# A change to a kernel

A Trainium2 kernel in raw Bass. Each change is traced through the code before it is run; then its result is given, and at the end why.

## The inputs

From the reference program:

~~~python
kernel_name = 'mk_decoder_preln_d1_seqx_r8_183c75'
~~~

The reference program's inputs, by name, type and shape:

~~~text
x: float32 [16, 128, 256]
ctx_2048: float32 [16, 128, 256]
L0_attn_Wq: float32 [256, 256]
L0_attn_Wk: float32 [256, 256]
L0_attn_Wv: float32 [256, 256]
L0_attn_Wo: float32 [256, 256]
L0_attn_conv_w: float32 [256, 4]
L0_attn_conv_b: float32 [256]
L0_attn_Wig: float32 [256, 256]
L0_attn_b_ig: float32 [256]
L0_attn_Wog: float32 [256, 256]
L0_attn_b_og: float32 [256]
L0_attn_Wg: float32 [16, 256]
L0_attn_b_g: float32 [16]
L0_attn_gn_w: float32 [256]
L0_attn_gn_b: float32 [256]
L0_attn_mn_w: float32 [256]
L0_attn_mn_b: float32 [256]
L0_xattn_ssm_kernel: float32 [16, 256]
L0_xattn_D: float32 [16]
L0_ffn_router_w: float32 [32, 256]
L0_ffn_w_gate: float32 [32, 128, 256]
L0_ffn_w_up: float32 [32, 128, 256]
L0_ffn_w_down: float32 [32, 256, 128]
~~~

## The kernel

This version passes the check below. Parts that the changes do not touch are left out, as marked.

~~~python
from contextlib import ExitStack
import concourse.bass as bass
from concourse import mybir
ALU = mybir.AluOpType
ACT = mybir.ActivationFunctionType
AX = mybir.AxisListType
F32 = mybir.dt.float32
BF16 = mybir.dt.bfloat16
I32 = mybir.dt.int32
U32 = mybir.dt.uint32
B, T, C = 16, 128, 256
P = 128
NC = C // P
NTOK = B * T
HEADS, HD = 16, 16
KC = 4
XH, XD = 16, 8
NPAIR = XD * (XD + 1) // 2
G = 2
NG = B // G
GT = G * T
E, TOPK, INNER = 32, 4, 128
NSLOT = NTOK * TOPK
NTILE = (NSLOT + E * (P - 1)) // P + 1
NTILE += -NTILE % 8
ELOW = 7
GUW = NC * 2 * INNER
LN_EPS = 1e-5
NB = 8
NR = 4
AHEAD = 2
NZ = 16
RT_SEL, RT_CUM, RT_STEPS = 10, 13, 17
PLAN_DONE = 19
class Signal:
    def __init__(self, sem, per):
        self.sem, self.per = sem, per
    def now(self, g, k=None):
        return (g + 1) * self.per + (self.per if k is None else k)
    def before(self, g, k=None):
        return g * self.per + (self.per if k is None else k)
def pair_offset(s):
    return s * XD - s * (s - 1) // 2
def program(nc, x, ctx_t, w_qk, w_v, w_ig, w_g, w_og, w_o, w_rt, cols, rows, toep, dskip,
            w_gu, w_dn, consts, iotas, out):
    with ExitStack() as stack:
        def sb(name, shape, dt=F32):
            return stack.enter_context(nc.sbuf_tensor(name, shape, dt))
        def sem(name):
            return stack.enter_context(nc.semaphore(name))
        def signal(name, per):
            return Signal(sem(name), per)
        hn_dram = nc.dram_tensor("hn_scratch", [NTOK, C], F32, kind="Internal").ap()
        rows_dram = nc.dram_tensor("rows_scratch", [E * NTOK, 1], F32, kind="Internal").ap()
        z_dram = nc.dram_tensor("z_scratch", [NTILE * P, C], F32, kind="Internal").ap()
        X2 = sb("X2", [P, B, C])
        WQK = sb("WQK", [P, NC, 2 * C])
        WV = sb("WV", [P, NC, C])
        WIG = sb("WIG", [P, NC, C])
        WG = sb("WG", [P, NC, C])
        WOG = sb("WOG", [P, NC, C])
        WO = sb("WO", [P, NC, C])
        WRT = sb("WRT", [P, NC, E])
        COLS = sb("COLS", [P, NC, 10])
        ROWS = sb("ROWS", [P, 2, C])
        TOEP = sb("TOEP", [P, XH, C])
        DSK = sb("DSK", [P, XH])
        CST = sb("CST", [P, 3, P])
        IOT = sb("IOT", [P, 4, P])
        TRI = sb("TRI", [P, 2, P], BF16)
        WDN = sb("WDN", [P, E * C])
        WGU = sb("WGU", [P, E * GUW])
        taken = [ELOW * GUW]
        def high(n):
            first = taken[0]
            taken[0] += n
            return WGU[:, first:first + n]
        PAIRS = NC * G * XH * NPAIR
        YB = sb("YB", [P, 2 * PAIRS])
# ... lines 80 to 88 left out
        def as_tok(f):
            return f.rearrange("p (b c) -> p b c", b=G)
        def as_chan(f):
            return f.rearrange("p (c t) -> p c t", c=NC)
        xn, y, sg, v, kv, ksq_f, qsq_f, qn, ig = (high(G * C) for _ in range(9))
        bt, gam, og, qw, qb = (high(G * C) for _ in range(5))
        mem, msq, o, yo, xq = (high(G * C) for _ in range(5))
        qT, cv, hn, hT = (high(G * C) for _ in range(4))
        def per_head(f):
            return f.rearrange("p (r d) -> p r d", d=HD)
# ... lines 99 to 111 left out
        d3 = sb("d3", [P, G * HEADS])
# ... lines 113 to 115 left out
        r3 = sb("r3", [P, G * HEADS])
# ... lines 117 to 123 left out
        ixf = sb("ixf", [P, G, TOPK])
        wsum = sb("wsum", [P, 2, G])
        WT = sb("WT", [P, B, TOPK])
        OH = sb("OH", [P, B, TOPK * E], BF16)
# ... lines 128 to 130 left out
        posr = sb("posr", [P, B, TOPK])
        place_f = sb("place_f", [P, G, TOPK])
        place = sb("place", [P, G * TOPK], U32)
        number = sb("number", [P, G * TOPK])
# ... lines 135 to 137 left out
        OH_Q = OH[:, :, :].rearrange("p b (k e) -> p (b k) e", k=TOPK)
# ... lines 139 to 150 left out
        GIDX = plan_f[:, NTILE:2 * NTILE].bitcast(I32)
        slot_f = plan_f[:, 3 * NTILE:3 * NTILE + B * TOPK]
        SLOT = sb("SLOT", [P, B * TOPK], U32)
        gcol = sb("gcol", [P, NB], U32)
        def ybuf(k):
            return YB[:, k * C:(k + 1) * C]
# ... lines 157 to 162 left out
        pA, pB, pC = (stack.enter_context(nc.psum_tensor(n, [P, 1024], F32)) for n in ("pA", "pB", "pC"))
        pY = stack.enter_context(nc.psum_tensor("pY", [P, 2, 512], F32))
        pV, pK = pA[:, 0:512], pA[:, 512:]
# ... lines 166 to 169 left out
        WDN_E = WDN[:, :].rearrange("p (e n) -> p e n", n=C)
        WGU_E = WGU[:, :].rearrange("p (q n) -> p q n", n=2 * INNER)
# ... lines 172 to 178 left out
        CONVB, BIG, BG, BOG, GNW, GNB = range(KC, KC + 6)
# ... lines 180 to 193 left out
        sig_y = signal("sig_y", 1)
        xc_ready = signal("xc_ready", 1)
# ... lines 196 to 198 left out
        v_out = signal("v_out", 1)
# ... lines 200 to 205 left out
        kv_step = signal("kv_step", 1)
# ... lines 207 to 225 left out
        o_step = signal("o_step", 7)
        osq = signal("osq", 1)
        ovar = signal("ovar", 1)
        d3_ready = signal("d3_ready", 1)
        r3_ready = signal("r3_ready", 1)
        o_tr = signal("o_tr", 1)
        oT_out = signal("oT_out", 2)
        gated = signal("gated", 1)
# ... lines 234 to 241 left out
        prods = signal("prods", 2 * XD - 1)
# ... lines 243 to 251 left out
        rt = signal("rt", RT_STEPS)
# ... lines 253 to 262 left out
        numbers_out = sem("numbers_out")
        numbered = signal("numbered", 1)
# ... lines 265 to 283 left out
        def _(sp):
# ... lines 285 to 295 left out
            def load_group(g):
                sp.wait_ge(x_in.sem, x_in.now(g - 1))
                sp.nop(nofuse=True)
                sp.dma_start(X2[:, bass.ds(G * g, G), :],
                             x[bass.ds(G * g, G)].rearrange("b t c -> t b c")).then_inc(x_in.sem, 16)
                sp.wait_ge(ctx_in.sem, ctx_in.now(g - 1))
                sp.wait_ge(pairs.sem, pairs.now(g - 1))
                sp.nop(nofuse=True)
                sp.dma_start(ctx_f[:], ctx_t[bass.ds(g, 1)].rearrange("g p n -> (g p) n"))\
                    .then_inc(ctx_in.sem, 16)
            def store_hn(g):
                sp.wait_ge(h_ready.sem, h_ready.now(g))
                sp.wait_ge(hn_stored.sem, hn_stored.before(g))
                sp.nop(nofuse=True)
                sp.dma_start(hn_dram[bass.ds(GT * g, GT), :].rearrange("(b t) c -> t b c", t=T), as_tok(hn))\
                    .then_inc(hn_stored.sem, 16)
            load_group(1)
            sp.wait_ge(zero_set, 1)
            sp.dma_start(rows_dram.rearrange("(p n) o -> p (n o)", p=P), prod_f[:, 0:E * NTOK // P])\
                .then_inc(rows_zero, 16)
            load_group(2)
            sp.dma_start(WGU[:, 0:ELOW * GUW], w_gu[:, 0:ELOW * GUW]).then_inc(gu_in, 16)
            sp.dma_start(WDN[:, :], w_dn).then_inc(gu_in, 16)
            with sp.Fori(3, NG) as g:
                load_group(g)
                store_hn(g - 3)
            for g in range(NG - 3, NG - 1):
                store_hn(g)
            last = NG - 1
            sp.wait_ge(redd.sem, redd.now(last))
            sp.wait_ge(y2_tr.sem, y2_tr.now(last))
            sp.wait_ge(lg_mm.sem, lg_mm.now(last))
            store_hn(last)
            sp.wait_ge(hn_stored.sem, hn_stored.now(last))
            sp.dma_start(WGU[:, ELOW * GUW:], w_gu[:, ELOW * GUW:]).then_inc(high_in, 16)
            with sp.Fori(0, NTILE // NR) as i:
                for u in range(NR):
                    sp.wait_ge(res_ready, NR * i + u + 1 + AHEAD)
                    sp.nop(nofuse=True)
                    sp.dma_start(z_dram[bass.ds(P * (NR * i + u), P), :], res[u]).then_inc(z_stored[u], 16)
            for n in range(B):
                sp.wait_ge(comb, TOPK * (n + 1))
                sp.dma_start(out[n], X2[:, n, :]).then_inc(out_stored, 16)
            sp.wait_ge(out_stored, 16 * B)
        @block.gpsimd
        def _(pool):
            for s in (numbered, *factor, qw_ready, qb_ready, gam_ready, pairs):
                pool.sem_inc(s.sem, s.per)
            pool.memset(half[:], -0.5).then_inc(half_set, 1)
            pool.memset(xnT[:, :, :, 0:KC - 1], 0.0).then_inc(half_set, 1)
            pool.wait_ge(half_set, 2)
            def norm_factors(g, i):
                f = factor[i]
                pool.wait_ge(aggr[i].sem, aggr[i].now(g))
                pool.wait_ge(normed[i].sem, normed[i].before(g))
                pool.nop(nofuse=True)
                nc.gpsimd.tensor_scalar(rs[:, i, :], mv[:, i, :, 1], LN_EPS, None, ALU.add).then_inc(f.sem, 1)
                nc.gpsimd.tensor_scalar(nmean[:, i, :], mv[:, i, :, 0], -1.0, None, ALU.mult).then_inc(f.sem, 1)
                pool.wait_ge(f.sem, f.now(g, 2))
                pool.nop(nofuse=True)
                nc.gpsimd.tensor_tensor(rstd[:, i, :], rs[:, i, :], half[:, 0:G], ALU.pow).then_inc(f.sem, 1)
                pool.wait_ge(f.sem, f.now(g, 3))
                pool.nop(nofuse=True)
                nc.gpsimd.tensor_tensor(nmr[:, i, :], nmean[:, i, :], rstd[:, i, :], ALU.mult).then_inc(f.sem, 1)
            def body(i, one, two, three, four):
                g, g2, g3, g4 = i, i - 1, i - 2, i - 3
                if one:
                    norm_factors(g, 0)
                if two:
                    pool.wait_ge(ctx_in.sem, ctx_in.now(g2))
                    pool.wait_ge(y_mm.sem, y_mm.before(g2))
                    pool.nop(nofuse=True)
                    for s in range(XD):
                        n, off = XD - s, pair_offset(s)
                        nc.gpsimd.tensor_tensor(kvp[:, :, off:off + n], ctxm[:, :, 0:n], ctxm[:, :, s:XD],
                                                ALU.mult).then_inc(pairs.sem, 1)
                if four:
                    pool.wait_ge(rows_zero, 16)
                    pool.wait_ge(rt.sem, rt.now(g4))
                    pool.nop(nofuse=True)
                    for q in range(G * TOPK):
                        pool.indirect_dma_start(out=rows_dram,
                                                out_offset=bass.IndirectOffsetOnAxis(place[:, q:q + 1], 0),
                                                in_=number[:, q:q + 1], in_offset=None).then_inc(numbers_out, 16)
                if one:
                    pool.wait_ge(gam_out.sem, gam_out.now(g))
                    pool.nop(nofuse=True)
                    pool.memset(gam.rearrange("p (q t) -> p q t", t=T)[:, :, 0:1], 0.0).then_inc(gam_ready.sem, 1)
                    pool.wait_ge(const_in[3], 16 * 3)
                    pool.wait_ge(qn_ready.sem, qn_ready.now(g))
                    pool.wait_ge(o_step.sem, o_step.before(g, 3))
                    pool.nop(nofuse=True)
                    nc.gpsimd.tensor_tensor(as_tok(qw), as_tok(qn), ROWS[:, 0:1, :].to_broadcast([P, G, C]),
                                            ALU.mult).then_inc(qw_ready.sem, 1)
                if three:
                    norm_factors(g3, 2)
                if two:
                    norm_factors(g2, 1)
                if one:
                    nc.gpsimd.tensor_tensor(as_tok(qb), as_tok(qn), ROWS[:, 1:2, :].to_broadcast([P, G, C]),
                                            ALU.mult).then_inc(qb_ready.sem, 1)
                if four:
                    pool.wait_ge(numbers_out, 16 * G * TOPK * (g4 + 1))
                    pool.nop(nofuse=True)
                    pool.sem_inc(numbered.sem, 1)
            body(0, True, False, False, False)
            body(1, True, True, False, False)
            body(2, True, True, True, False)
            with pool.Fori(3, NG) as i:
                body(i, True, True, True, True)
            body(NG, False, True, True, True)
            body(NG + 1, False, False, True, True)
            body(NG + 2, False, False, False, True)
            pool.wait_ge(plan, 11)
            pool.indirect_dma_start(out=tile_rows, out_offset=None,
                                    in_=rows_dram.rearrange("(t p) o -> t (p o)", p=P),
                                    in_offset=bass.IndirectOffsetOnAxis(first[:, 0:1], 0)).then_inc(rows_in, 16)
            def gather(t, u):
                pool.wait_ge(gcol_ready, t + 1)
                pool.nop(nofuse=True)
                pool.indirect_dma_start(out=xg[u], out_offset=None, in_=hn_dram,
                                        in_offset=bass.IndirectOffsetOnAxis(gcol[:, u:u + 1], 0))\
                    .then_inc(gathered[u], 16)
            pool.wait_ge(hn_stored.sem, hn_stored.now(NG - 1))
            for u in range(NB):
                gather(u, u)
            with pool.Fori(0, NTILE // NB - 1) as i:
                for u in range(NB):
                    pool.wait_ge(xg_tr, NB * i + u + 1)
                    gather(NB * i + u + NB, u)
            for i in range(NR):
                pool.wait_ge(z_stored[i], 16 * (NTILE // NR))
            for q in range(B * TOPK):
                if q >= NZ:
                    pool.wait_ge(comb, q - NZ + 1)
                pool.indirect_dma_start(out=z_buf[q % NZ], out_offset=None, in_=z_dram,
                                        in_offset=bass.IndirectOffsetOnAxis(SLOT[:, q:q + 1], 0))\
                    .then_inc(z_in[q % NZ], 16)
        @block.tensor
        def _(pe):
            for s in (xn_tr, v_mm, k_mm, q_mm, ig_mm, gam_mm, kv_tr, og_mm, mem_tr, o_tr, wo_mm, q2_tr,
                      y_mm, y2_tr, h_tr, lg_mm, rank_mm):
                pe.sem_inc(s.sem, s.per)
            for s in (gu_mm, hid_tr, dn_mm):
                pe.sem_inc(s, AHEAD)
            def transposed(src, dst, signal_):
                for c in range(NC):
                    for b in range(G):
                        last = nc.tensor.transpose(as_chan(dst)[:, c, b * T:(b + 1) * T],
                                                   as_tok(src)[:, b, c * P:(c + 1) * P], ident)
                last.then_inc(signal_.sem, 1)
            def by_channel(dst, w, rhs, signal_):
                for c in range(NC):
                    for k in range(NC):
                        last = nc.tensor.matmul(as_chan(dst)[:, c, :], w[:, k, c * P:(c + 1) * P],
                                                as_chan(rhs)[:, k, :], start=(k == 0), stop=(k == NC - 1))
                last.then_inc(signal_.sem, 1)
            def by_token(dst, lhs, w, signal_):
                for b in range(G):
                    for k in range(NC):
                        last = nc.tensor.matmul(as_tok(dst)[:, b, :], lhs(k, b), w[:, k, :],
                                                start=(k == 0), stop=(k == NC - 1))
                last.then_inc(signal_.sem, 1)
            def toeplitz(g, twos):
                for w in twos:
                    pe.wait_ge(y_out.sem, y_out.now(g, w - 1))
                    for h in (2 * w, 2 * w + 1):
                        for lc in range(NC):
                            for mc in range(lc + 1):
                                last = nc.tensor.matmul(
                                    pY[:, w % 2, 0:Y2].rearrange("p (c b h n) -> p c b h n", c=NC, b=G, h=2)
                                    [:, lc, :, h % 2, :],
                                    TOEP[:, h, (lc - mc) * P:(lc - mc + 1) * P], kvp_h[:, mc, :, h, :],
                                    start=(mc == 0), stop=(mc == lc))
                    last.then_inc(y_mm.sem, 1)
            def body(i, one, two, three, four):
                g, g2, g3, g4 = i, i - 1, i - 2, i - 3
                def feature(k, b):
                    return xnT[:, k, b, KC - 1:]
                if two:
                    pe.wait_ge(mem_ready.sem, mem_ready.now(g2))
                    pe.wait_ge(x1_ready.sem, x1_ready.before(g2))
                    for b in range(G):
                        for c in range(NC):
# ... lines 480 to 483 left out
                if one:
                    pe.wait_ge(const_in[0], 16 * 2)
                    pe.wait_ge(xn_ready.sem, xn_ready.now(g))
                    pe.wait_ge(bt_ready.sem, bt_ready.before(g))
                    transposed(xn, pX, xn_tr)
                    pe.wait_ge(const_in[1], 16 * 2)
                    pe.wait_ge(half_set, 2)
                    pe.wait_ge(xnT_ready.sem, xnT_ready.now(g))
                    pe.wait_ge(ig_ready.sem, ig_ready.before(g))
                    by_token(pV, feature, WV[:, :, :], v_mm)
                    pe.wait_ge(gam_out.sem, gam_out.before(g))
                    by_token(pK, feature, WQK[:, :, C:2 * C], k_mm)
                    pe.wait_ge(og_ready.sem, og_ready.before(g))
                    if four:
                        pe.wait_ge(rt.sem, rt.now(g4, 2))
                    by_token(pQ, feature, WQK[:, :, 0:C], q_mm)
                if four:
                    pe.wait_ge(toep_ready, 2)
                    pe.wait_ge(rt.sem, rt.now(g4, RT_SEL))
                    for b in range(G):
                        bank = ranks[:, b * E:(b + 1) * E]
# ... lines 505 to 507 left out
                        last = nc.tensor.matmul(bank, TRI[:, 1, :], cum[:, :], start=False, stop=True)
                    last.then_inc(rank_mm.sem, 1)
                if two:
                    pe.wait_ge(toep_ready, 1)
                    pe.wait_ge(pairs.sem, pairs.now(g2))
                    toeplitz(g2, range(4))
                    pe.wait_ge(o_step.sem, o_step.now(g2))
                    pe.wait_ge(q2T_ready.sem, q2T_ready.before(g2))
                    transposed(o, pT, o_tr)
                if one:
# ... lines 518 to 524 left out
                if three:
                    pe.wait_ge(redd.sem, redd.now(g3))
                    if two:
                        pe.wait_ge(oT_out.sem, oT_out.now(g2))
# ... lines 529 to 537 left out
                if one:
                    pe.wait_ge(kv_ready.sem, kv_ready.now(g))
                    if four:
                        pe.wait_ge(rt.sem, rt.now(g4, RT_CUM + 1))
                    transposed(kv, pX, kv_tr)
                if two:
# ... lines 544 to 547 left out
                if three:
                    pe.wait_ge(h_ready.sem, h_ready.now(g3))
                    pe.wait_ge(x2_ready.sem, x2_ready.now(g3))
                    transposed(hn, pT, h_tr)
                if two:
# ... lines 553 to 555 left out
                if three:
                    pe.wait_ge(hT_ready.sem, hT_ready.now(g3))
                if two:
                    transposed(xq, pT, q2_tr)
# ... lines 560 to 575 left out
            body(NG + 2, False, False, False, True)
            pe.wait_ge(rt.sem, rt.now(NG - 1, RT_CUM))
            nc.tensor.matmul(pB[0:E, 0:1], cum[:, :], TRI[:, 1, 0:1], start=True, stop=True).then_inc(cnt_mm, 1)
            pe.wait_ge(plan, 6)
            nc.tensor.matmul(pA[:, 0:E], ntb[:, :], tri_lt, start=True, stop=True)
# ... lines 581 to 588 left out
            def rows_T(u):
                for k in range(NC):
                    last = nc.tensor.transpose(pA[:, (u % 2) * 512 + k * P:(u % 2) * 512 + (k + 1) * P],
                                               xg[u % NB][:, k * P:(k + 1) * P], ident)
                last.then_inc(xg_tr, 1)
            def gate_up(t, u, e):
                pe.wait_ge(xgT_ready, t + 1 + AHEAD)
                pe.wait_ge(hid_ready, t + 1)
                for k in range(NC):
                    last = nc.tensor.matmul(pB[:, (u % 2) * 512:(u % 2) * 512 + 2 * INNER],
                                            xgT[u % 2][:, k * P:(k + 1) * P], WGU_E[:, bass.ds(e * NC + k, 1), :],
                                            start=(k == 0), stop=(k == NC - 1))
                last.then_inc(gu_mm, 1)
            def hidden_T(t, u):
                pe.wait_ge(hid_ready, t + 1 + AHEAD)
                nc.tensor.transpose(pY[:, u % 2, 0:P], hid[u % 2], ident).then_inc(hid_tr, 1)
            def down(t, u, e):
                pe.wait_ge(hidT_ready, t + 1 + AHEAD)
                pe.wait_ge(res_ready, t + 1)
                nc.tensor.matmul(pC[:, (u % 2) * 512:(u % 2) * 512 + C], hidT[u % 2],
                                 WDN_E[:, bass.ds(e, 1), :], start=True, stop=True).then_inc(dn_mm, 1)
            def experts_of(t, n):
                _, e = nc.values_load_multi_w_load_instructions(
                    etile[0:1, bass.ds(t, n)], engines=(mybir.EngineType.PE,), min_val=0, max_val=E - 1,
                    skip_runtime_bounds_check_because="the plan clamps them")
                return e
# ... lines 615 to 645 left out
        def _(act):
# ... lines 647 to 653 left out
            def evict_y(g, twos):
                for w in twos:
                    act.wait_ge(y_mm.sem, y_mm.now(g, w + 1))
                    nc.scalar.activation(y_heads[:, :, 2 * w * NPAIR:2 * (w + 1) * NPAIR],
                                         pY[:, w % 2, 0:Y2].rearrange("p (q m) -> p q m", q=NC * G),
                                         ACT.Copy).then_inc(y_out.sem, 1)
            def normalize(g, dst, i):
                act.wait_ge(factor[i].sem, factor[i].now(g))
                act.nop(nofuse=True)
                for b in range(G):
                    last = nc.scalar.activation(as_tok(dst)[:, b, :], X2[:, bass.ds(G * g + b, 1), :]
                                                .rearrange("p b c -> p (b c)"), ACT.Identity,
                                                scale=rstd[:, i, b:b + 1], bias=nmr[:, i, b:b + 1])
                last.then_inc(normed[i].sem, 1)
            def gate_out(g, mm, src, dst, bias, ready):
                act.wait_ge(mm.sem, mm.now(g))
                for c in range(NC):
                    nc.scalar.activation(as_chan(dst)[:, c, :], as_chan(src)[:, c, :], ACT.Sigmoid,
                                         bias=COLS[:, c, bias:bias + 1]).then_inc(ready.sem, 1)
            def body(i, one, two, three, four):
                g, g2, g3, g4 = i, i - 1, i - 2, i - 3
                if two:
                    act.wait_ge(mem_tr.sem, mem_tr.now(g2))
                    nc.scalar.activation(msq, pM, ACT.Square).then_inc(memsq.sem, 1)
                if four:
                    act.wait_ge(rt.sem, rt.now(g4, 2))
                    nc.scalar.activation(pe_[:], lg[:], ACT.Exp).then_inc(ex_ready.sem, 1)
                if one:
# ... lines 682 to 685 left out
                if one:
                    act.wait_ge(const_in[0], 16 * 2)
                    act.wait_ge(xn_tr.sem, xn_tr.now(g))
                    act.wait_ge(conv.sem, conv.before(g))
                    act.wait_ge(og_mm.sem, og_mm.before(g))
                    for c in range(NC):
                        nc.scalar.activation(xnT[:, c, :, KC - 1:],
# ... lines 693 to 713 left out
                if two:
                    if three:
                        act.wait_ge(prods.sem, prods.now(g3))
                    evict_y(g2, (0, 1))
                if one:
# ... lines 719 to 734 left out
                if three:
                    act.wait_ge(hn_stored.sem, hn_stored.before(g3))
                    normalize(g3, hn, 2)
                if two:
# ... lines 739 to 745 left out
                if three:
                    act.wait_ge(h_tr.sem, h_tr.now(g3))
                    nc.scalar.activation(hT, pT, ACT.Copy).then_inc(hT_ready.sem, 1)
                if two:
# ... lines 750 to 760 left out
            def rows_out(t, u):
                act.wait_ge(xg_tr, t + 1)
                act.wait_ge(gu_mm, t + 1)
                nc.scalar.activation(xgT[u % 2], pA[:, (u % 2) * 512:(u % 2) * 512 + C], ACT.Copy)\
                    .then_inc(xgT_ready, 1)
            def gate(t, u):
                act.wait_ge(gu_mm, t + 1 + AHEAD)
                act.wait_ge(hid_ready, t + 1)
                nc.scalar.activation(act_g[u % 2], pB[:, (u % 2) * 512:(u % 2) * 512 + INNER], ACT.Silu)\
                    .then_inc(silu_ready, 1)
# ... lines 771 to 781 left out
        def _(dve):
# ... lines 783 to 788 left out
            nc.vector.memset(eps[:], LN_EPS).then_inc(eps_set, 1)
            nc.vector.memset(prod_f[:, 0:E * NTOK // P], 0.0).then_inc(zero_set, 1)
            nc.vector.memset(cum[:], 0.0).then_inc(plan, 1)
            nc.vector.memset(TRI[:, 1, :], 1.0).then_inc(plan, 1)
            def x2_of(g, b=None):
                return X2[:, bass.ds(G * g, G), :] if b is None else \
                    X2[:, bass.ds(G * g + b, 1), :].rearrange("p b c -> p (b c)")
            def statistics(g, i):
                dve.wait_ge(factor[i].sem, factor[i].before(g))
                dve.nop(nofuse=True)
                for b in range(G):
                    nc.vector.bn_stats(st[:, i, b, :], x2_of(g, b)).then_inc(stats[i].sem, 1)
                dve.wait_ge(stats[i].sem, stats[i].now(g))
                dve.nop(nofuse=True)
                for b in range(G):
                    nc.vector.bn_aggr(mv[:, i, b, :], st[:, i, b, :]).then_inc(aggr[i].sem, 1)
            qTq = qT.rearrange("p (q i) -> p q i", i=XD)
            def products(g, first, last):
                for s in range(first, last):
                    n, off = XD - s, pair_offset(s)
                    nc.vector.tensor_tensor(prod[:, :, s * XD:s * XD + n * (XD + 1) - XD:XD + 1],
                                            yq[:, :, off:off + n], qTq[:, :, 0:n], ALU.mult).then_inc(prods.sem, 1)
                    if s:
                        nc.vector.tensor_tensor(prod[:, :, s:s + n * (XD + 1) - XD:XD + 1],
                                                yq[:, :, off:off + n], qTq[:, :, s:XD], ALU.mult)\
                            .then_inc(prods.sem, 1)
            def sum_products(g, lc):
                n = G * C // NC
                nc.vector.tensor_reduce(cv[:, lc * n:(lc + 1) * n],
                                        prod_f[:, lc * n * XD:(lc + 1) * n * XD].rearrange("p (r i) -> p r i", i=XD),
                                        AX.X, ALU.add).then_inc(redd.sem, 1)
            def bc(f, n):
                return f.rearrange("p (b o) -> p b o", o=1).to_broadcast([P, G, n])
            def small(f):
                return f.rearrange("p (r o) -> p r o", o=1).to_broadcast([P, G * HEADS, HD])
            def body(i, one, two, three, four):
                g, g2, g3, g4 = i, i - 1, i - 2, i - 3
                done = [0]
                def rt_step(ins):
                    done[0] += 1
                    ins.then_inc(rt.sem, 1)
                def rt_wait():
                    dve.wait_ge(rt.sem, rt.now(g4, done[0]))
                    dve.nop(nofuse=True)
                if two:
                    dve.wait_ge(gam_ready.sem, gam_ready.now(g2))
                    dve.wait_ge(bt_ready.sem, bt_ready.now(g2))
                    dve.wait_ge(mem_tr.sem, mem_tr.before(g2))
                    for c in range(NC):
                        nc.vector.tensor_tensor_scan(as_chan(mem)[:, c, :], as_chan(gam)[:, c, :],
# ... lines 839 to 843 left out
                if four:
                    dve.wait_ge(lg_mm.sem, lg_mm.now(g4))
                    logits = logits_f.rearrange("p (b e) -> p b e", b=G)
                    dve.nop(nofuse=True)
                    rt_step(nc.vector.tensor_reduce(lmax[:], logits, AX.X, ALU.max))
                if four:
                    rt_wait()
                    rt_step(nc.vector.tensor_tensor(lg[:], logits, bc(lmax[:, :], E), ALU.subtract))
                if three:
                    if not four:
                        dve.wait_ge(rows_zero, 16)
                    dve.wait_ge(q2T_ready.sem, q2T_ready.now(g3))
                    dve.wait_ge(y_out.sem, y_out.now(g3))
                    dve.wait_ge(redd.sem, redd.before(g3))
                    products(g3, 0, 3)
                if two:
                    dve.wait_ge(memsq.sem, memsq.now(g2))
                    nc.vector.tensor_reduce(s2[:], per_head(msq), AX.X, ALU.add).then_inc(memvar.sem, 1)
                if four:
                    dve.wait_ge(ex_ready.sem, ex_ready.now(g4))
                    dve.nop(nofuse=True)
                    rt_step(nc.vector.tensor_reduce(psm[:, 0, :], pe_[:], AX.X, ALU.add))
                if two and not three and one:
# ... lines 867 to 871 left out
                    last.then_inc(toep_ready, 1)
                    nc.vector.tensor_copy(TRI[:, 0, :], IOT[:, 3, :]).then_inc(toep_ready, 1)
                if three:
                    products(g3, 3, 4)
                if four:
                    rt_wait()
                    rt_step(nc.vector.reciprocal(psm[:, 1, :], psm[:, 0, :]))
                if three:
                    products(g3, 4, 5)
                if four:
                    rt_wait()
                    rt_step(nc.vector.tensor_tensor(pr[:], pe_[:], bc(psm[:, 1, :], E), ALU.mult))
                if two:
                    dve.wait_ge(d2_ready.sem, d2_ready.now(g2))
                    nc.vector.reciprocal(r2[:], d2[:]).then_inc(r2_ready.sem, 1)
                if four:
                    rt_wait()
                    for b in range(G - 1):
                        nc.vector.max(m8[:, b, :], pr[:, b, :])
# ... lines 891 to 895 left out
                if four:
                    rt_wait()
                    for b in range(G - 1):
                        nc.vector.max_index(ix[:, b, :], m8[:, b, :], pr[:, b, :])
                    rt_step(nc.vector.max_index(ix[:, G - 1, :], m8[:, G - 1, :], pr[:, G - 1, :]))
                if two:
                    dve.wait_ge(qw_ready.sem, qw_ready.now(g2))
                    dve.wait_ge(o_step.sem, o_step.now(g2, 1))
                    nc.vector.tensor_tensor(o, o, qw, ALU.mult).then_inc(o_step.sem, 1)
                if four:
                    rt_wait()
                    rt_step(nc.vector.tensor_copy(ixf[:], ix[:, :, 0:TOPK]))
                if two:
                    dve.wait_ge(qb_ready.sem, qb_ready.now(g2))
                    dve.wait_ge(o_step.sem, o_step.now(g2, 2))
                    nc.vector.tensor_tensor(o, o, qb, ALU.add).then_inc(o_step.sem, 1)
                if four:
                    oh_g = OH[:, bass.ds(G * g4, G), :]
                    rt_wait()
                    rt_step(nc.vector.tensor_tensor(
                        oh_g.rearrange("p b (k e) -> p (b k) e", k=TOPK),
                        IOT[:, 0:1, 0:E].to_broadcast([P, G * TOPK, E]),
                        ixf[:, :, :].rearrange("p b (k o) -> p (b k) o", o=1).to_broadcast([P, G * TOPK, E]),
                        ALU.is_equal))
                if two:
                    dve.wait_ge(o_step.sem, o_step.now(g2, 3))
                    nc.vector.tensor_reduce(mu[:], per_head(o), AX.X, ALU.add).then_inc(o_step.sem, 1)
                if four:
                    rt_wait()
                    with nc.allow_low_precision("zeros and ones"):
                        rt_step(nc.vector.tensor_reduce(sel[:], oh_g.rearrange("p b (k e) -> p b e k", k=TOPK),
                                                        AX.X, ALU.add))
                    assert done[0] == RT_SEL
                if two:
                    dve.wait_ge(o_step.sem, o_step.now(g2, 4))
                    nc.vector.tensor_scalar(mu[:], mu[:], 1.0 / HD, None, ALU.mult).then_inc(o_step.sem, 1)
                if three:
                    products(g3, 5, 6)
                if two:
                    dve.wait_ge(o_step.sem, o_step.now(g2, 5))
                    nc.vector.tensor_tensor(per_head(o), per_head(o), small(mu[:, :]), ALU.subtract)\
                        .then_inc(o_step.sem, 1)
                if one:
                    for j in range(1, KC):
                        for c in range(NC):
                            if j == 1:
                                dve.wait_ge(tap0.sem, tap0.now(g, c + 1))
                            else:
                                dve.wait_ge(conv.sem, conv.now(g, 2 * (j - 1) - 1 + c))
                            yc = as_chan(y)[:, c, :].rearrange("p (b t) -> p b t", b=G)
                            nc.vector.scalar_tensor_tensor(yc, xnT[:, c, :, KC - 1 - j:KC - 1 - j + T],
                                                           COLS[:, c, KC - 1 - j:KC - j], yc, ALU.mult, ALU.add)\
                                .then_inc(conv.sem, 1)
                if two:
                    dve.wait_ge(osq.sem, osq.now(g2))
                    nc.vector.tensor_reduce(s3[:], per_head(msq), AX.X, ALU.add).then_inc(ovar.sem, 1)
                if three:
                    products(g3, 6, XD)
                if four:
                    rt_wait()
                    with nc.allow_low_precision("counts up to 16"):
                        nc.vector.tensor_reduce(selg[:], sel[:, :, :].rearrange("p b e -> p e b"), AX.X, ALU.add)
                    rt_step(nc.vector.tensor_reduce(wsum[:, 0, :], m8[:, :, 0:TOPK], AX.X, ALU.add))
                if one:
                    dve.wait_ge(ksq.sem, ksq.now(g))
                    nc.vector.tensor_reduce(ss[:, G * HEADS:], per_head(ksq_f), AX.X, ALU.add)\
                        .then_inc(ssum.sem, 1)
                    dve.wait_ge(qsq.sem, qsq.now(g))
                    nc.vector.tensor_reduce(ss[:, 0:G * HEADS], per_head(qsq_f), AX.X, ALU.add)\
                        .then_inc(ssum.sem, 1)
                    dve.wait_ge(ssum.sem, ssum.now(g))
                    nc.vector.tensor_scalar(ss[:], ss[:], 1e-24, None, ALU.max).then_inc(ssmax.sem, 1)
                if four:
                    rt_wait()
                    rt_step(nc.vector.reciprocal(wsum[:, 1, :], wsum[:, 0, :]))
                if four:
                    rt_wait()
                    nc.vector.tensor_tensor(WT[:, bass.ds(G * g4, G), :], m8[:, :, 0:TOPK],
                                            bc(wsum[:, 1, :], TOPK), ALU.mult)
                    dve.wait_ge(rank_mm.sem, rank_mm.now(g4))
                    rt_step(nc.vector.tensor_tensor(cum[:, :], cum[:, :], selg[:, :], ALU.add))
                    assert done[0] == RT_CUM
                if four:
                    rt_wait()
                    rt_step(nc.vector.tensor_tensor(
                        tmp_oh[:, :].rearrange("p (b k e) -> p b k e", b=G, k=TOPK),
                        ranks.rearrange("p (b o e) -> p b o e", b=G, o=1).to_broadcast([P, G, TOPK, E]),
                        oh_g.rearrange("p b (k e) -> p b k e", k=TOPK), ALU.mult))
                if four:
                    rt_wait()
                    rt_step(nc.vector.tensor_reduce(posr[:, bass.ds(G * g4, G), :],
                                                    tmp_oh[:, :].rearrange("p (b k e) -> p b k e", b=G, k=TOPK),
                                                    AX.X, ALU.add))
                    rt_wait()
                    rt_step(nc.vector.scalar_tensor_tensor(place_f[:], ixf[:], float(NTOK),
                                                           posr[:, bass.ds(G * g4, G), :], ALU.mult, ALU.add))
                    rt_wait()
                    dve.wait_ge(numbered.sem, numbered.before(g4))
                    dve.nop(nofuse=True)
                    nc.vector.tensor_copy(number[:], IOT[:, 1, bass.ds(G * TOPK * g4, G * TOPK)])
                    rt_step(nc.vector.tensor_copy(place[:], place_f[:, :, :].rearrange("p b k -> p (b k)")))
                    assert done[0] == RT_STEPS
                if three:
                    dve.wait_ge(prods.sem, prods.now(g3))
                    sum_products(g3, 0)
                if two:
                    dve.wait_ge(d3_ready.sem, d3_ready.now(g2))
                    nc.vector.reciprocal(r3[:], d3[:]).then_inc(r3_ready.sem, 1)
                    dve.wait_ge(r3_ready.sem, r3_ready.now(g2))
                    nc.vector.tensor_tensor(per_head(o), per_head(o), small(r3[:, :]), ALU.mult)\
                        .then_inc(o_step.sem, 1)
                if one:
                    dve.wait_ge(sig_y.sem, sig_y.now(g))
                    nc.vector.tensor_tensor(y, y, sg, ALU.mult).then_inc(xc_ready.sem, 1)
                    dve.wait_ge(v_out.sem, v_out.now(g))
                    nc.vector.tensor_tensor(kv, pK, v, ALU.mult).then_inc(kv_step.sem, 1)
                if three:
                    sum_products(g3, 1)
                if two:
                    dve.wait_ge(oT_out.sem, oT_out.now(g2))
                    nc.vector.tensor_tensor(yo, yo, og, ALU.mult).then_inc(gated.sem, 1)
                if one:
                    dve.wait_ge(nqk_ready.sem, nqk_ready.now(g))
                    nc.vector.reciprocal(rqk[:], nqk[:]).then_inc(rqk_ready.sem, 1)
                    dve.wait_ge(kv_step.sem, kv_step.now(g))
                    dve.wait_ge(rqk_ready.sem, rqk_ready.now(g))
                    nc.vector.tensor_tensor(per_head(kv), per_head(kv), small(rqk[:, G * HEADS:]), ALU.mult)\
                        .then_inc(kv_ready.sem, 1)
                    dve.wait_ge(qb_ready.sem, qb_ready.before(g))
                    nc.vector.tensor_tensor(per_head(qn), per_head(pQ), small(rqk[:, 0:G * HEADS]), ALU.mult)\
                        .then_inc(qn_ready.sem, 1)
                if three:
                    dve.wait_ge(y2_tr.sem, y2_tr.now(g3))
                    nc.vector.tensor_tensor(x2_of(g3), as_tok(pT), x2_of(g3), ALU.add).then_inc(x2_ready.sem, 1)
                if three:
                    dve.wait_ge(x2_ready.sem, x2_ready.now(g3))
                    statistics(g3, 2)
                if two:
                    dve.wait_ge(wo_mm.sem, wo_mm.now(g2))
                    nc.vector.tensor_tensor(x2_of(g2), as_tok(pM), x2_of(g2), ALU.add).then_inc(x1_ready.sem, 1)
                    dve.wait_ge(x1_ready.sem, x1_ready.now(g2))
                    statistics(g2, 1)
                if one:
                    dve.wait_ge(kv_tr.sem, kv_tr.now(g))
                    dve.wait_ge(ig_ready.sem, ig_ready.now(g))
                    dve.wait_ge(mem_ready.sem, mem_ready.before(g))
                    nc.vector.tensor_tensor(bt, pX, ig, ALU.mult).then_inc(bt_ready.sem, 1)
            body(0, True, False, False, False)
            body(1, True, True, False, False)
            body(2, True, True, True, False)
            with dve.Fori(3, NG) as i:
                body(i, True, True, True, True)
            body(NG, False, True, True, True)
            body(NG + 1, False, False, True, True)
            body(NG + 2, False, False, False, True)
            def step(ins, value):
                ins.then_inc(plan, 1)
                dve.wait_ge(plan, value)
            dve.wait_ge(cnt_mm, 1)
            step(nc.vector.tensor_scalar(nti[:, 0:1], pB[0:E, 0:1], float(P - 1), None, ALU.add), 3)
            step(nc.vector.tensor_scalar(nti[:, 1:2], nti[:, 0:1], 7, None, ALU.arith_shift_right), 4)
            step(nc.vector.tensor_copy(ntf[:], nti[:, 1:2]), 5)
            step(nc.vector.tensor_copy(ntb[:], ntf[:, 0:1].to_broadcast([E, P])), 6)
            dve.wait_ge(start_mm, 1)
            step(nc.vector.tensor_scalar(over, IOT[0:E, 0, 0:NTILE], pA[0:E, 512:513], None, ALU.is_ge), 7)
            step(nc.vector.tensor_copy(start[:], pA[:, 0:E]), 8)
            dve.wait_ge(etile_mm, 1)
            step(nc.vector.scalar_tensor_tensor(first_f[:, 0:1], pB[0:NTILE, 0:1], float(NTOK // P), part,
                                                ALU.mult, ALU.add), 9)
            step(nc.vector.tensor_tensor(first_f[:, 1:2], first_f[:, 0:1], pB[0:NTILE, 1:2], ALU.subtract), 10)
            step(nc.vector.tensor_scalar(first[:], first_f[:, 1:2], float(E * NTOK // P - 1), None, ALU.min), 11)
            step(nc.vector.tensor_scalar(etile[:, 0:NTILE], pB[0:1, 512:512 + NTILE], float(E - 1), None,
                                         ALU.min), 12)
            step(nc.vector.tensor_tensor(oh_prod, OH[:, :, :].rearrange("p b (k e) -> p (b k) e", k=TOPK),
                                         start[:, :].rearrange("p (o e) -> p o e", o=1)
                                         .to_broadcast([P, B * TOPK, E]), ALU.mult), 13)
            step(nc.vector.tensor_reduce(starts[:], oh_prod, AX.X, ALU.add), 14)
            step(nc.vector.scalar_tensor_tensor(slot_f, starts[:], float(P),
                                                posr[:, :, :].rearrange("p b k -> p (b k)"),
                                                ALU.mult, ALU.add), 15)
            step(nc.vector.tensor_copy(SLOT[:], slot_f), 16)
            dve.wait_ge(rows_tr, 1)
            step(nc.vector.tensor_scalar(row1, pA[:, 0:NTILE], -1.0, 0.0, ALU.add, ALU.max), 17)
            step(nc.vector.tensor_copy(GIDX, row1), 18)
            step(nc.vector.tensor_scalar(GIDX, GIDX, 2, None, ALU.arith_shift_right), PLAN_DONE)
            def gather_column(t, u):
                nc.vector.tensor_copy(gcol[:, u:u + 1], GIDX[:, bass.ds(t, 1)].bitcast(U32)).then_inc(gcol_ready, 1)
            for u in range(NB):
                gather_column(u, u)
            def result_out(t, u, i):
                if i is not None:
                    dve.wait_ge(z_stored[u % NR], 16 * (NB // NR) * i + 16 * (u // NR))
                dve.wait_ge(dn_mm, t + 1 + AHEAD)
                nc.vector.tensor_copy(res[u % NR], pC[:, (u % 2) * 512:(u % 2) * 512 + C]).then_inc(res_ready, 1)
            def hidden(t, u, i, first=False):
                dve.wait_ge(silu_ready, t + 1 + AHEAD)
                dve.wait_ge(hid_tr, t + 1)
                nc.vector.tensor_tensor(hid[u % 2], act_g[u % 2],
                                        pB[:, (u % 2) * 512 + INNER:(u % 2) * 512 + 2 * INNER], ALU.mult)\
                    .then_inc(hid_ready, 1)
                if not first:
                    result_out(t - 1, (u - 1) % NB, i if u or i is None else i - 1)
                dve.wait_ge(hid_tr, t + 1 + AHEAD)
                dve.wait_ge(dn_mm, t + 1)
                nc.vector.tensor_copy(hidT[u % 2], pY[:, u % 2, 0:P]).then_inc(hidT_ready, 1)
# ... lines 1101 to 1122 left out
_OUTS = [((B, T, C), "float32")]
def kernel(**inputs):
# ... lines 1125 to 1130 left out
    def chunked(w):
        return np.ascontiguousarray(w.reshape(NC, P, -1).transpose(1, 0, 2))
# ... lines 1133 to 1152 left out
    before = np.arange(E)[:, None] < np.arange(E)[None, :]
# ... lines 1154 to 1166 left out
    for name, v in data.items():
        v = np.ascontiguousarray(v)
        arrays[f"in_{name}"] = v
        args.append(nc.dram_tensor(f"in_{name}", v.shape, mb.dt.from_np(v.dtype), kind="ExternalInput").ap())
    args.append(nc.dram_tensor("out_0", _OUTS[0][0], mb.dt.from_np(np.dtype("float32")), kind="ExternalOutput").ap())
# ... lines 1172 to 1175 left out
~~~

## The check

Each version is built for the chip and then run in the instruction-level simulator with its race detector on. The run must end, and the outputs must be finite and agree with the reference within bounds. A version can fail by a data race, a semaphore race, a deadlock, NaN or inf, wrong values, a read of memory that it has not written, or a refusal by the build. The simulator fills memory that was never written with NaN and refuses most reads of bytes that still belong to an earlier tile. The race detector takes semaphore waits and drains, with what follows from them, as order. Queue order serves between TensorE's matmuls and transposes, except in the row-tile case below; on another engine it does not order a compute instruction's write after an earlier compute instruction's read, whatever the distance. It also counts as data races, when nothing orders them, two engines on one PSUM bank and 32-partition quadrant, reads included; two matmuls from different row tiles of one tiling mode into one bank and quadrant; and two Pool instructions in which different Q7 cores both read or both write the same 16 partitions, the cores being counted from each operand's start partition. A wait on an engine's compute instruction covers its earlier compute instructions. Most reads of SBUF or PSUM bytes last written under another tensor's name are refused, padding included.

## Change 1, to the kernel above

~~~diff
--- before.py
+++ after.py
@@ -357,8 +357,8 @@
                 pool.wait_ge(f.sem, f.now(g, 3))
                 pool.nop(nofuse=True)
                 nc.gpsimd.tensor_tensor(nmr[:, i, :], nmean[:, i, :], rstd[:, i, :], ALU.mult).then_inc(f.sem, 1)
-            def body(i, one, two, three, four):
-                g, g2, g3, g4 = i, i - 1, i - 2, i - 3
+            def body(i, one, two, three, five):
+                g, g2, g3, g5 = i, i - 1, i - 2, i - 4
                 if one:
                     norm_factors(g, 0)
                 if two:
@@ -369,9 +369,9 @@
                         n, off = XD - s, pair_offset(s)
                         nc.gpsimd.tensor_tensor(kvp[:, :, off:off + n], ctxm[:, :, 0:n], ctxm[:, :, s:XD],
                                                 ALU.mult).then_inc(pairs.sem, 1)
-                if four:
+                if five:
                     pool.wait_ge(rows_zero, 16)
-                    pool.wait_ge(rt.sem, rt.now(g4))
+                    pool.wait_ge(rt.sem, rt.now(g5))
                     pool.nop(nofuse=True)
                     for q in range(G * TOPK):
                         pool.indirect_dma_start(out=rows_dram,
@@ -394,18 +394,20 @@
                 if one:
                     nc.gpsimd.tensor_tensor(as_tok(qb), as_tok(qn), ROWS[:, 1:2, :].to_broadcast([P, G, C]),
                                             ALU.mult).then_inc(qb_ready.sem, 1)
-                if four:
-                    pool.wait_ge(numbers_out, 16 * G * TOPK * (g4 + 1))
+                if five:
+                    pool.wait_ge(numbers_out, 16 * G * TOPK * (g5 + 1))
                     pool.nop(nofuse=True)
                     pool.sem_inc(numbered.sem, 1)
             body(0, True, False, False, False)
             body(1, True, True, False, False)
             body(2, True, True, True, False)
-            with pool.Fori(3, NG) as i:
+            body(3, True, True, True, False)
+            with pool.Fori(4, NG) as i:
                 body(i, True, True, True, True)
             body(NG, False, True, True, True)
             body(NG + 1, False, False, True, True)
             body(NG + 2, False, False, False, True)
+            body(NG + 3, False, False, False, True)
             pool.wait_ge(plan, 11)
             pool.indirect_dma_start(out=tile_rows, out_offset=None,
                                     in_=rows_dram.rearrange("(t p) o -> t (p o)", p=P),
@@ -968,6 +970,15 @@
                 if four:
                     rt_wait()
                     rt_step(nc.vector.reciprocal(wsum[:, 1, :], wsum[:, 0, :]))
+                if three:
+                    dve.wait_ge(prods.sem, prods.now(g3))
+                    sum_products(g3, 0)
+                if two:
+                    dve.wait_ge(d3_ready.sem, d3_ready.now(g2))
+                    nc.vector.reciprocal(r3[:], d3[:]).then_inc(r3_ready.sem, 1)
+                    dve.wait_ge(r3_ready.sem, r3_ready.now(g2))
+                    nc.vector.tensor_tensor(per_head(o), per_head(o), small(r3[:, :]), ALU.mult)\
+                        .then_inc(o_step.sem, 1)
                 if four:
                     rt_wait()
                     nc.vector.tensor_tensor(WT[:, bass.ds(G * g4, G), :], m8[:, :, 0:TOPK],
@@ -975,45 +986,27 @@
                     dve.wait_ge(rank_mm.sem, rank_mm.now(g4))
                     rt_step(nc.vector.tensor_tensor(cum[:, :], cum[:, :], selg[:, :], ALU.add))
                     assert done[0] == RT_CUM
+                if one:
+                    dve.wait_ge(sig_y.sem, sig_y.now(g))
+                    nc.vector.tensor_tensor(y, y, sg, ALU.mult).then_inc(xc_ready.sem, 1)
+                    dve.wait_ge(v_out.sem, v_out.now(g))
+                    nc.vector.tensor_tensor(kv, pK, v, ALU.mult).then_inc(kv_step.sem, 1)
                 if four:
                     rt_wait()
                     rt_step(nc.vector.tensor_tensor(
                         tmp_oh[:, :].rearrange("p (b k e) -> p b k e", b=G, k=TOPK),
                         ranks.rearrange("p (b o e) -> p b o e", b=G, o=1).to_broadcast([P, G, TOPK, E]),
                         oh_g.rearrange("p b (k e) -> p b k e", k=TOPK), ALU.mult))
+                if three:
+                    sum_products(g3, 1)
+                if two:
+                    dve.wait_ge(oT_out.sem, oT_out.now(g2))
+                    nc.vector.tensor_tensor(yo, yo, og, ALU.mult).then_inc(gated.sem, 1)
                 if four:
                     rt_wait()
                     rt_step(nc.vector.tensor_reduce(posr[:, bass.ds(G * g4, G), :],
                                                     tmp_oh[:, :].rearrange("p (b k e) -> p b k e", b=G, k=TOPK),
                                                     AX.X, ALU.add))
-                    rt_wait()
-                    rt_step(nc.vector.scalar_tensor_tensor(place_f[:], ixf[:], float(NTOK),
-                                                           posr[:, bass.ds(G * g4, G), :], ALU.mult, ALU.add))
-                    rt_wait()
-                    dve.wait_ge(numbered.sem, numbered.before(g4))
-                    dve.nop(nofuse=True)
-                    nc.vector.tensor_copy(number[:], IOT[:, 1, bass.ds(G * TOPK * g4, G * TOPK)])
-                    rt_step(nc.vector.tensor_copy(place[:], place_f[:, :, :].rearrange("p b k -> p (b k)")))
-                    assert done[0] == RT_STEPS
-                if three:
-                    dve.wait_ge(prods.sem, prods.now(g3))
-                    sum_products(g3, 0)
-                if two:
-                    dve.wait_ge(d3_ready.sem, d3_ready.now(g2))
-                    nc.vector.reciprocal(r3[:], d3[:]).then_inc(r3_ready.sem, 1)
-                    dve.wait_ge(r3_ready.sem, r3_ready.now(g2))
-                    nc.vector.tensor_tensor(per_head(o), per_head(o), small(r3[:, :]), ALU.mult)\
-                        .then_inc(o_step.sem, 1)
-                if one:
-                    dve.wait_ge(sig_y.sem, sig_y.now(g))
-                    nc.vector.tensor_tensor(y, y, sg, ALU.mult).then_inc(xc_ready.sem, 1)
-                    dve.wait_ge(v_out.sem, v_out.now(g))
-                    nc.vector.tensor_tensor(kv, pK, v, ALU.mult).then_inc(kv_step.sem, 1)
-                if three:
-                    sum_products(g3, 1)
-                if two:
-                    dve.wait_ge(oT_out.sem, oT_out.now(g2))
-                    nc.vector.tensor_tensor(yo, yo, og, ALU.mult).then_inc(gated.sem, 1)
                 if one:
                     dve.wait_ge(nqk_ready.sem, nqk_ready.now(g))
                     nc.vector.reciprocal(rqk[:], nqk[:]).then_inc(rqk_ready.sem, 1)
@@ -1024,9 +1017,20 @@
                     dve.wait_ge(qb_ready.sem, qb_ready.before(g))
                     nc.vector.tensor_tensor(per_head(qn), per_head(pQ), small(rqk[:, 0:G * HEADS]), ALU.mult)\
                         .then_inc(qn_ready.sem, 1)
+                if four:
+                    rt_wait()
+                    rt_step(nc.vector.scalar_tensor_tensor(place_f[:], ixf[:], float(NTOK),
+                                                           posr[:, bass.ds(G * g4, G), :], ALU.mult, ALU.add))
                 if three:
                     dve.wait_ge(y2_tr.sem, y2_tr.now(g3))
                     nc.vector.tensor_tensor(x2_of(g3), as_tok(pT), x2_of(g3), ALU.add).then_inc(x2_ready.sem, 1)
+                if four:
+                    rt_wait()
+                    dve.wait_ge(numbered.sem, numbered.before(g4))
+                    dve.nop(nofuse=True)
+                    nc.vector.tensor_copy(number[:], IOT[:, 1, bass.ds(G * TOPK * g4, G * TOPK)])
+                    rt_step(nc.vector.tensor_copy(place[:], place_f[:, :, :].rearrange("p b k -> p (b k)")))
+                    assert done[0] == RT_STEPS
                 if three:
                     dve.wait_ge(x2_ready.sem, x2_ready.now(g3))
                     statistics(g3, 2)
~~~

### Trace

1. Hunks in diff order.
- Pool `body` signature: the fourth flag `four` with `g4 = i - 3` becomes `five` with `g5 = i - 4`.
- Pool scatter block: it runs for `g5`, waits `rt.now(g5)`, and reads `place` and `number`. Semaphore `numbers_out`.
- Pool tail of the body: it waits `numbers_out` for `g5 + 1` groups, then increments `numbered`.
- Pool trips: `body(3, ..., False)` is peeled, the loop becomes `Fori(4, NG)`, and `body(NG + 3, ...)` is added.
- DVE, after the `wsum` reciprocal: `sum_products(g3, 0)` and the r3 pair are inserted (`redd`, `r3_ready`, `o_step`).
- DVE, after the `cum` add: `y*sg` and `kv = pK*v` are inserted (`xc_ready`, `kv_step`).
- DVE, after the `tmp_oh` product: `sum_products(g3, 1)` and `yo*og` are inserted (`gated`).
- DVE: the `place_f`, `number` and `place` steps leave their old place, and the blocks above are deleted from theirs.
- DVE: `place_f` now comes after `qn`; `number` and `place` come after the `x2_of(g3)` add and before `statistics(g3, 2)`.

2. Pool trip count. Group g5 needs 0..7 (NG = 16 // 2 = 8). `Fori(4, 8)` gives g5 = 0..3, `body(8)` gives 4, `body(9)` gives 5, `body(10)` gives 6, `body(11)` gives 7. Each group is scattered once. Flags one, two and three: body(3) still runs g = 3, g2 = 2, g3 = 1, and bodies 8 and 9 keep theirs. The count closes on `body(NG + 3, False, False, False, True)`.

3. DVE step count. The `rt_step` calls keep their order: the `cum` add is still step 13, which the assertion `done[0] == RT_CUM` tests; `tmp_oh` is 14, `posr` 15, `place_f` 16, `place` 17, tested by `done[0] == RT_STEPS`. Each `rt_wait()` still asks for the preceding step, and with the `rt_step` calls in the same order no assertion trips.

4. Are moved DVE blocks still behind their producers? `sum_products(g3, 0)` carries `dve.wait_ge(prods.sem, prods.now(g3))`, and all `products` calls stand earlier in the body. The r3 pair keeps its `d3_ready` and `r3_ready` waits. `y*sg` keeps `sig_y`, `kv` keeps `v_out`, and `yo*og` keeps `oT_out`. No wait was lost with a moved block.

5. Do the new positions make DVE wait on something that in turn waits on DVE, on the PE side? In trip i PE waits `rt.now(g4, RT_SEL)` before the rank matmuls, and that step is earlier on DVE. The wait on `rank_mm` stands after the r3 pair; the r3 pair asks ACT for `d3_ready`, the chain from `ovar`, whose lines are left out. Before the change DVE also reached that wait after `ovar` in the same body. PE's `kv_tr` asks for `rt.now(g4, RT_CUM + 1)`, step 14, which DVE issues before `oT_out` is waited for, so that chain can move. The printed lines show no circle here; the ACT order around it is left out.

6. Is `tmp_oh` or `ranks` overwritten by the moved work? PE rewrites `pX` for `kv_tr` only after `kv_ready` and step 14, and `kv_ready` stands after the `tmp_oh` product on DVE. The allocation of `tmp_oh` and `pX` is left out, so aliasing cannot be settled further.

7. `numbered`, with real values. `Signal.before(g)` is `g * per + per` and `now(g)` is `(g + 1) * per + per`; `numbered` has per = 1, and Pool starts it at 1 through `pool.sem_inc(s.sem, s.per)`.
- DVE trip 3: g4 = 0, `numbered.before(0)` = 1. It passes at once.
- DVE trip 4: g4 = 1, `numbered.before(1)` = 2. This needs one `pool.sem_inc(numbered.sem, 1)`.
- Where is that first increment? Pool body(3) has `five` False, so it makes none. The first is at the end of Pool body(4), with g5 = 0.
Before the change, Pool body(3) made it with g4 = 0, one trip ahead of DVE's trip 4.

8. Can Pool body(4) reach its end while DVE sits at the `numbered` wait of trip 4? Among Pool's waits, in order:
- `norm_factors(4, 0)`: `aggr[0].now(4)`, from `statistics` of index 0, in left-out DVE lines.
- `pairs` work for g2 = 3, then the scatter: `rt.now(0)` = 34, all of group 0's steps, finished in DVE trip 3. It passes.
- `qn_ready.now(4)`: DVE issues `qn` in trip 4 above the `place` steps. It passes.
- `if three: norm_factors(g3, 2)` with g3 = 2: `pool.wait_ge(aggr[2].sem, aggr[2].now(2))`.
- `norm_factors(g2, 1)` with g2 = 3: `aggr[1].now(3)`.
- Then `qb`, then the `numbers_out` wait, and only then the increment.

9. Who raises `aggr[2]` for group 2? `statistics(g3, 2)` on DVE with g3 = 2 is in trip 4, and it stands directly after the moved block that contains `dve.wait_ge(numbered.sem, numbered.before(g4))`. `bn_aggr` is its only printed source of increments. DVE waits in program order, so `statistics(2, 2)` is not issued until `numbered` reaches 2. The same holds for `statistics(g2, 1)` with g2 = 3, further down still.
So DVE trip 4 waits for the last instruction of Pool body(4), and Pool body(4) waits for DVE instructions behind that wait. No other printed line increments `numbered`. The circle is closed.

10. Does any slack break it? An initial value on `aggr[2]` would be its usual one period, and `now(2)` counts that period plus groups 0, 1 and 2; otherwise the factors for group 2 would use stale `mv`. Pool's own queue cannot pass the wait: `norm_factors(g3, 2)` precedes `pool.sem_inc(numbered.sem, 1)` in every trip with three and five set. In the old order the DVE wait asked for group i - 4, which Pool body(i - 1) had signalled, so no such circle existed.

11. Is reuse of `number` and `place` ordered before that point? Trip 3 writes them; Pool body(4) reads them after `rt.now(0)`; the rewrite in trip 4 waits on `numbered`. `place_f` has only DVE as reader. That side is sound, which is why the delayed signal matters.

12. Weighing: the circle between `numbered` and `aggr[2]` at trip 4 does not depend on timing. Aliases of `tmp_oh` in left-out lines could only add a possible race in trip 3, and nothing printed shows one. The forecast is that DVE and Pool stop in trip 4, with the remaining engines stalling behind them, and the run never ends.

Verdict before the run: it deadlocks (chance of passing: 3 in 100).

### Result

The version deadlocked.

~~~text
DeadlockException: Deadlock detected!
simulate(): machine quiescent with 5 timeline(s) still parked — deadlock:
  Core 0: PL waits for DVE, DVE waits for PL.
  The program has branches, so an instruction said to be still to come may never run.
  Core 0: PL is stuck at I-534 (EventSemaphore, just before kernel.py:352): aggr2 (Sem116) is 6 and must be >= 8. DVE I-3958 (BNStatsAggregate, kernel.py:806) adds 1 on each pass of its loop, and DVE is stuck in that loop at I-3924; 5 more instructions would add to it.
  Core 0: DVE is stuck at I-3924 (EventSemaphore, just before kernel.py:1031): numbered (Sem194) is 1 and must be >= 2. PL I-574 (EventSemaphore, just after kernel.py:395) would add 1, but comes 21 instructions after I-534, where PL is stuck; 4 more instructions would add to it.
  Core 0: PE is stuck at I-1645 (EventSemaphore, just before kernel.py:446): h_ready (Sem177) is 3 and must be >= 4. ACT I-3113 (Activation, kernel.py:666) adds 1 on each pass of its loop, and ACT is stuck in that loop at I-3095; 2 more instructions would add to it.
  Core 0: ACT is stuck at I-3095 (EventSemaphore, just before kernel.py:666): factor2 (Sem119) is 12 and must be >= 16. PL I-535 (TensorScalarPtr, kernel.py:352) would add 1, but comes 1 instruction after I-534, where PL is stuck; 11 more instructions would add to it.
  Core 0: SP is stuck at I-118 (EventSemaphore, just before kernel.py:304): pairs (Sem170) is 40 and must be >= 48. PL I-473 (TensorTensor, kernel.py:370) adds 1 on each pass of its loop, and PL is stuck in that loop at I-534; 15 more instructions would add to it.
~~~

## Trying a fix

Steps 8 and 9 already found this. Pool waits for `aggr2` at 8 but has 6, inside `norm_factors(g3, 2)`; DVE waits for `numbered` at 2 but has 1. The repair must put the increment of `numbered` before Pool's waits for `aggr[2]` and `aggr[1]`, keeping the delayed scatter and DVE's new order.

~~~diff
--- before.py
+++ after.py
@@ -388,15 +388,15 @@
                     nc.gpsimd.tensor_tensor(as_tok(qw), as_tok(qn), ROWS[:, 0:1, :].to_broadcast([P, G, C]),
                                             ALU.mult).then_inc(qw_ready.sem, 1)
-                if three:
-                    norm_factors(g3, 2)
-                if two:
-                    norm_factors(g2, 1)
-                if one:
-                    nc.gpsimd.tensor_tensor(as_tok(qb), as_tok(qn), ROWS[:, 1:2, :].to_broadcast([P, G, C]),
-                                            ALU.mult).then_inc(qb_ready.sem, 1)
                 if five:
                     pool.wait_ge(numbers_out, 16 * G * TOPK * (g5 + 1))
                     pool.nop(nofuse=True)
                     pool.sem_inc(numbered.sem, 1)
+                if three:
+                    norm_factors(g3, 2)
+                if two:
+                    norm_factors(g2, 1)
+                if one:
+                    nc.gpsimd.tensor_tensor(as_tok(qb), as_tok(qn), ROWS[:, 1:2, :].to_broadcast([P, G, C]),
+                                            ALU.mult).then_inc(qb_ready.sem, 1)
             body(0, True, False, False, False)
             body(1, True, True, False, False)
~~~

In trip 4 Pool had passed `gam_out` and `qn_ready` and stood at `aggr2`, so it now reaches the increment first. What remains is the wait for scatters already issued, which need nothing from DVE. `number` and `place` stay protected by the full `numbers_out` count, and no count changes. The main risk is a race over aliases in left-out lines that the deadlock hid; trips 3 and 4 ran far enough to make that less likely. Chance of passing: 85 in 100.

The patched version passed the check.

The pass confirms that the early increment opens the circle, and the simulator met no race in the moved DVE work; the patched version was not run on a chip. It cures the fault, keeping the later scatter and DVE's new order. Where `five` is set, `norm_factors(g3, 2)`, `norm_factors(g2, 1)` and `qb` now stand behind the wait for the scatters. The forecast's alias risk was a guess at left-out lines.

## Why change 1 failed

The rule is in the code: each engine passes its waits in program order, so an increment that another engine waits for must not stand behind a wait that only instructions behind that engine's own wait can satisfy.

In the passing kernel the DVE wait for `numbered` also preceded `statistics(g3, 2)`, but Pool had signalled group i - 4 at the end of its previous body, which needed nothing from DVE's trip i.

A chip would hang too; the Trainium skill's page on debugging hangs lists an unsatisfiable set of semaphore waits as a cause (not run there).

The trace in hindsight. Step 9 decided it, with step 7's values 1 and 2 and step 10's comparison with the old order. Two phrases are false. Step 12 allows aliases of `tmp_oh` to add a race only "in trip 3"; DVE also issues the `tmp_oh` product and the moved blocks around it in trip 4, ahead of the wait for `numbered` where it stopped. Step 9: "No other printed line increments `numbered`"; the preload `pool.sem_inc(s.sem, s.per)` also does, and supplies the 1, as step 7 had counted. Steps 5 and 6 rested on left-out lines (the ACT order, the place of `tmp_oh`). The patched version keeps those moves and passes, so the simulator met no circle or race there.

To carry over. When a change delays one engine's work by a trip, recount which trip now raises the semaphore that frees the shared buffers, and check that no wait ahead of that increment needs instructions behind the other engine's wait for it.
